# A change to a kernel

A Trainium2 kernel in raw Bass. Each change is traced through the code before it is run; then its result is given, and at the end why.

## The inputs

From the reference program:

~~~python
kernel_name = 'mk_decoder_postln_d1_seqx_r4_7d43ac'
~~~

The reference program's inputs, by name, type and shape:

~~~text
x: float32 [32, 256, 256]
ctx_1024: float32 [32, 256, 256]
mask_BxSxS2_bf0: bool [32, 256, 256]
L0_attn_lmlg: float32 [256]
L0_attn_theta: float32 [256]
L0_attn_last_conv_init: float32 [256]
L0_xattn_Wq: float32 [256, 256]
L0_xattn_bq: float32 [256]
L0_xattn_Wk: float32 [256, 256]
L0_xattn_bk: float32 [256]
L0_xattn_Wv: float32 [256, 256]
L0_xattn_bv: float32 [256]
L0_xattn_ln_g: float32 [256]
L0_xattn_ln_b: float32 [256]
L0_ffn_scale: float32 [256]
L0_ffn_centroids: float32 [8, 256]
L0_ffn_up_w: float32 [8, 256, 1024]
L0_ffn_down_w: float32 [8, 512, 256]
~~~

## The kernel

This version passes the check below. Parts that the changes do not touch are left out, as marked.

~~~python
import numpy as np
import concourse.bass as bass
from concourse import mybir
from contextlib import ExitStack
F32 = mybir.dt.float32
F32R = mybir.dt.float32r
BF16 = mybir.dt.bfloat16
U32 = mybir.dt.uint32
I32 = mybir.dt.int32
ALU = mybir.AluOpType
ACT = mybir.ActivationFunctionType
AX = mybir.AxisListType
P = 128
SEQ, TOK, C = 32, 256, 256
NCH = C // P
NTC = TOK // P
H = 16
DH = C // H
HPC = H // NCH
E, HID = 8, 512
HCH = HID // P
UPW, DNW = NCH * 2 * HID, HCH * C
LN_EPS, RMS_EPS = 1e-5, 1e-6
ROWW = C + 2
CAP = SEQ * TOK + P
PAD = E * CAP
NTILES = SEQ * TOK // P + E - 1
SETUP_DVE = 23
CENT_SQ = 20
PICK = 6
SLOT = 6
PARAMS = 11
BIAS = 18
UP_STEPS = 26
UP_PARTS = 4
HI_AT = {(SEQ - 3, 14): (0,), (SEQ - 2, 4): (1,), (SEQ - 2, 8): (4,), (SEQ - 1, 1): (2,), (SEQ - 1, 6): (3,)}
LO_AT = {(SEQ - 2, 3): (0,), (SEQ - 2, 10): (1,), (SEQ - 1, 3): (4,), (SEQ - 1, 8): (2,), (SEQ - 1, 13): (3,)}
PIECES = (0, 1, 4, 2, 3, 5, 6, 7)
EARLY = 12
LEAD = 13
UNROLL = 8
NOID = 1 << 20
STACK = 3 * DH
AUG = STACK + 1
TWO_PI_A = 6.28125
TWO_PI_B = float(np.float32(2 * np.pi - TWO_PI_A))
TWO_PI_C = float(np.float32(2 * np.pi - TWO_PI_A - TWO_PI_B))
ROUND = 1.5 * 2 ** 23
class Item:
    def __init__(self, i, k):
        self.i, self.k = i, k
        self.runtime = not isinstance(i, int)
    def __add__(self, d):
        return Item(self.i, self.k + d)
    def __sub__(self, d):
        return Item(self.i, self.k - d)
    def mod(self, m):
        return self.k % m
    def times(self, c, j=0):
        return self.i * (UNROLL * c) + (self.k * c + j) if self.runtime else self.k * c + j
    def uses(self, m):
        return self.i * (UNROLL // m) + (self.k // m + 1) if self.runtime else self.k // m + 1
    def edge(self):
        return not 5 <= self.k < SEQ - 3
    def within(self, lo, hi):
        return self.runtime or lo <= self.k < hi
def build(nc, x, ctx_in, lmlg, theta, last_conv, Wq, bq, Wk, bk, Wv, bv, ln_g, ln_b, ffn_scale, centroids, up_w, down_w, out):
    stack = ExitStack()
    with stack:
        def sb(name, shape, dt=F32):
            return stack.enter_context(nc.sbuf_tensor(name, shape, dt))
        def bank(name, scope=stack):
            return scope.enter_context(nc.psum_tensor(name, [P, 512], F32))
        def sem(name):
            return stack.enter_context(nc.semaphore(name))
        q_dram = nc.dram_tensor("q_pieces", (2, NCH, 2, P, TOK), F32)
        k_dram = nc.dram_tensor("k_pieces", (2, NCH, 2, P, TOK), F32)
        buckets = nc.dram_tensor("buckets", (PAD + P, ROWW), F32)
# ... lines 79 to 95 left out
        def sb1(name, shape, dt=F32):
            return phase1.enter_context(nc.sbuf_tensor(name, shape, dt))
# ... lines 98 to 104 left out
        k32 = sb1("k32", [P, NCH, TOK])
        q_hi = sb1("q_hi", [P, NCH, TOK], F32R)
        q_lo = sb1("q_lo", [P, NCH, TOK], F32R)
        k_hi = sb1("k_hi", [P, NCH, TOK], F32R)
        k_lo = sb1("k_lo", [P, NCH, TOK], F32R)
# ... lines 110 to 113 left out
        VW = DH + 1
        q_st0 = sb1("q_st0", [P, HPC, TOK], F32R)
        k_st0 = sb1("k_st0", [P, HPC, TOK], F32R)
        q_st1 = sb1("q_st1", [P, HPC, TOK], F32R)
        k_st1 = sb1("k_st1", [P, HPC, TOK], F32R)
        q_st, k_st = [q_st0, q_st1], [k_st0, k_st1]
        probs = sb1("probs", [P, 8, NTC, TOK])
        v_aug = sb1("v_aug", [P, 4, NTC, H * VW + 32 - VW])
# ... lines 122 to 143 left out
        before = sb1("before", [P, P], BF16)
# ... lines 145 to 148 left out
        neg_max = sb1("neg_max_sb", [P, 2, NTC, H])
        nm_row = sb1("nm_row", [HPC, TOK], F32R)
        lm_t, th_t, turns, angle, angle2 = (probs[:, k, 0, :] for k in range(5))
        trig = probs[:, 5]
# ... lines 153 to 179 left out
        def sb2(name, shape, dt=F32):
            return stack.enter_context(nc.sbuf_tensor(name, shape, dt))
# ... lines 182 to 185 left out
        names = """angles_in past_in params fill setup_pool setup_dve setup_act setup_pe pads ups ident_ok
            x_in0 x_in1 ctx_in0 ctx_in1 conv u_ok ln1 rstd1 x1_ok x1T_pe x1T_ok ctT_pe ctT_ok
            q_pe q_ok k_pe k_ok q_cut k_cut v_pe v_ok q_out0 q_out1 k_out0 k_out1 stack0 stack1 s_pe max_ok
            negT neg_ok neg_in0 neg_in1 t_pe exp_ok pv o_ev x_pe o_ok qn_pe qn_ok oq_ok lnx rstdx
            x1b_ok y_ok ln2 rstd2 x2_ok rms xw_ok offset nx_ok xnT_pe xnT_ok dist_pe pick rank_pe slot_ok
            id_ok scat0 scat1 pool_waits sp_waits dve_waits"""
        s = {n: sem(n) for n in names.split()}
        x_in, ctx_in_s, q_out, k_out, stack_in = ([s[a + "0"], s[a + "1"]] for a in ("x_in", "ctx_in", "q_out", "k_out", "stack"))
        neg_in, scat = [s["neg_in0"], s["neg_in1"]], [s["scat0"], s["scat1"]]
        def wait(eng, name, item, per=1, j=None):
            if not item.runtime and item.k >= SEQ:
                item, j = Item(0, SEQ - 1), per
            wait_value(eng, name, item.times(per, per if j is None else j))
        def wait_value(eng, name, v):
            sm = s[name] if isinstance(name, str) else name
            if isinstance(v, int):
                if v > 0:
                    eng.wait_ge(sm, v)
            else:
                eng.wait_ge(sm, v)
                after_register_wait(eng)
        def wait_ring(eng, sm, item, ring, per):
            if not item.runtime:
                while item.k >= SEQ:
                    item = item - ring
            wait_value(eng, sm, item.uses(ring) * per)
        def after_register_wait(eng):
            if eng.engine in (mybir.EngineType.Pool, mybir.EngineType.SP):
                eng.sem_inc(s["pool_waits" if eng.engine == mybir.EngineType.Pool else "sp_waits"], 1)
        def steps(eng, body, end=SEQ):
            for n in range(-2, end):
                body(Item(0, n))
        def active(item):
            return item.within(0, SEQ)
        x_v = x.rearrange("n (c p) d -> p (n c) d", p=P)
        c_v = ctx_in.rearrange("n (c p) d -> p (n c) d", p=P)
        def bcast(v):
            return v.rearrange("(a n) -> a n", a=1).to_broadcast([P, C])
        def experts():
            RING = 4
            MAIN = NTILES - EARLY
# ... lines 227 to 236 left out
            picked = sb2("picked", [1, MAIN, E])
            old = HPC * TOK + 8 * NTC * TOK + 4 * NTC * (H * VW + 32 - VW)
            sb2("beside_x1", [P, old - RING * ROWW - 2 * C - 4 * NCH * P - 2 * HID - 2 * HCH * P - 2 * C - 2 * DNW - 2 * MAIN * E])
            count = sb2("count", [1, E])
# ... lines 241 to 258 left out
            def const_wait(eng):
                if eng.engine in (mybir.EngineType.Pool, mybir.EngineType.SP):
                    eng.sem_inc(z["pool_waits" if eng.engine == mybir.EngineType.Pool else "sp_waits"], 1)
            def wait_value(eng, name, v):
                sm = z[name] if isinstance(name, str) else name
                if isinstance(v, int):
                    if v > 0:
                        eng.wait_ge(sm, v)
                else:
                    eng.wait_ge(sm, v)
                    const_wait(eng)
            def wait(eng, name, item, per=1, j=None):
                wait_value(eng, name, item.times(per, per if j is None else j))
            def wait_ring(eng, sm, item, ring, per):
                wait_value(eng, sm, item.uses(ring) * per)
            def steps(eng, body):
                loops = (NTILES - 2 - LEAD) // UNROLL
                for n in range(-2, LEAD):
                    body(Item(0, n))
                with eng.Fori(0, loops) as i:
                    for k in range(UNROLL):
                        body(Item(i, LEAD + k))
                for n in range(LEAD + UNROLL * loops, NTILES + 2):
                    body(Item(0, n))
            def is_step(t, k):
                return not t.runtime and t.k == k
            def active(item):
                return item.within(0, NTILES)
            def sync(sp):
                def tails(part):
                    sp.wait_ge(z["table"], 2)
                    for e in (2 * part, 2 * part + 1):
                        r = sp.value_load(tail_row[0:1, e:e + 1], min_val=0, max_val=PAD - P)
                        sp.dma_start(buckets[bass.ds(r, P), :], pad_row[:, :]).then_inc(z["tails"], 16)
                def load_down(d):
                    wait(sp, "y_pe", d - 2)
                    r = sp.value_load(tile_dn[0:1, bass.ds(d.times(1), 1)], min_val=0, max_val=(E - 1) * HCH)
                    sp.dma_start(dn_sb[:, d.mod(2)].rearrange("p (o n) -> p o n", o=HCH), dn_v[:, bass.ds(r, HCH), :]).then_inc(dn_in[d.mod(2)], 16)
                def step(t):
# ... lines 298 to 315 left out
                    for part in range(E // 2):
                        if is_step(n, 8 + part):
                            tails(part)
                sp.wait_ge(s["t_pe"], H * SEQ)
                sp.wait_ge(z["early"], EARLY_TABLE)
                for p in range(2):
# ... lines 322 to 364 left out
                def up(ps, xT, off):
                    terms = [(w, src, c) for c in range(NCH) for w, src in ((0, up_hi), (0, up_sb), (1, up_hi))]
                    for k, (w, src, c) in enumerate(terms):
                        last = t_.matmul(ps[:, :], xT[:, w, c * P:(c + 1) * P], src[:, bass.ds(off + c * 2 * HID, HID)],
                                         start=(k == 0), stop=(k == len(terms) - 1))
                    return last
# ... lines 371 to 411 left out
                def setup(ins):
                    done[0] += 1
                    ins.then_inc(z["early"], 1)
                    dve.wait_ge(z["early"], done[0])
# ... lines 416 to 442 left out
                def setup(ins):
                    done[0] += 1
                    ins.then_inc(z["table"], 1)
                    dve.wait_ge(z["table"], done[0])
# ... lines 447 to 513 left out
        with nc.Block() as block:
            @block.sync
            def _(sp):
                def load_x(item):
                    if not active(item):
                        return
                    p = item.mod(2)
                    wait(sp, "u_ok", item - 2)
                    sp.dma_start(xt[:, p], x_v[:, bass.ds(item.times(NTC), NTC), :]).then_inc(x_in[p], 16)
                def load_context(item):
                    if not active(item):
                        return
                    p = item.mod(2)
                    wait(sp, "ctT_pe", item - 2)
                    sp.dma_start(ct[:, p], c_v[:, bass.ds(item.times(NTC), NTC), :]).then_inc(ctx_in_s[p], 16)
                def send_neg(item, half):
                    if not active(item):
                        return
                    p = item.mod(2)
                    wait(sp, "neg_ok", item, 2, half + 1)
                    sp.dma_start(q_st[half][64 * p + STACK:64 * p + AUG, :, :].bitcast(F32),
                                 nm_row[:, :].bitcast(F32)).then_inc(neg_in[half], 16)
                def write_piece(item, dram, w, piece, out):
                    if active(item):
                        sp.dma_start(dram[item.mod(2), :, w].rearrange("o p t -> p o t"), piece[:, :, :].bitcast(F32))\
                            .then_inc(out[item.mod(2)], 16)
                def read_stack(item, half, st, dram, out, once, twice):
                    if not active(item):
                        return
                    p = item.mod(2)
                    b = 64 * p
                    wait_ring(sp, out[p], item, 2, 32)
                    wait(sp, "t_pe", item - 2, H, HPC * (half + 1))
                    pieces = dram[p, half].rearrange("w (c h) t -> (w c) h t", h=HPC)
                    sp.dma_start(st[half][b + once:b + once + DH, :, :].bitcast(F32), pieces[0:DH]).then_inc(stack_in[half], 16)
                    sp.dma_start(st[half][b + twice:b + twice + 2 * DH, :, :].bitcast(F32), pieces).then_inc(stack_in[half], 16)
                def read_q(item, half):
                    read_stack(item, half, q_st, q_dram, q_out, 0, DH)
                def read_k(item, half):
                    if item.k == 0:
                        sp.wait_ge(s["fill"], 3)
                    read_stack(item, half, k_st, k_dram, k_out, 2 * DH, 0)
                for dst, src in ((lm_t, lmlg), (th_t, theta)):
                    sp.dma_start(dst, bcast(src)).then_inc(s["angles_in"], 16)
                for c in range(NTC):
                    sp.dma_start(state[:, 0, c, :], bcast(last_conv)).then_inc(s["past_in"], 16)
                load_x(Item(0, 0))
                load_context(Item(0, 0))
                load_context(Item(0, 1))
                for dst, src in ((wq_sb, Wq), (wk_sb, Wk), (wv_sb, Wv)):
                    sp.dma_start(dst[:, :, :], src.rearrange("(o p) c -> p o c", p=P)).then_inc(s["params"], 16)
                for dst, src in ((bq_sb, bq), (bk_sb, bk), (scale_col, ffn_scale)):
                    sp.dma_start(dst[:, :], src.rearrange("(o p) -> p o", p=P), allow_slow_non_contiguous=True).then_inc(s["params"], 16)
                for dst, src in ((g_bc[:, :], ln_g), (b_bc[:, :], ln_b), (scale_bc[:, :], ffn_scale)):
                    sp.dma_start(dst, bcast(src)).then_inc(s["params"], 16)
                sp.dma_start(bv_bc, bcast(bv)).then_inc(s["params"], 16)
                sp.dma_start(cent, centroids).then_inc(s["params"], 16)
                def write_keys(item):
                    if active(item):
                        wait(sp, "k_ok", item, 4, 2)
                    write_piece(item, k_dram, 0, k_hi, k_out)
                    if active(item):
                        wait(sp, "k_cut", item)
                    write_piece(item, k_dram, 1, k_lo, k_out)
                def ups(k):
                    for part in range(k * E * UP_PARTS // UP_STEPS, (k + 1) * E * UP_PARTS // UP_STEPS):
                        e, n = part // UP_PARTS, UPW // UP_PARTS
                        row, col = divmod(part % UP_PARTS * n, 2 * HID)
                        at = part * n
                        sp.dma_start(up_sb[:, at:at + n].bitcast(F32), up_w[e, row * P:(row + 1) * P, col:col + n]).then_inc(s["ups"], 16)
                def step(t):
                    nxt, kv = t + 1, t + 2
                    load_x(t + 3)
                    load_context(t + 4)
                    send_neg(t - 1, 1)
                    if t.k == -2:
                        write_keys(kv)
                    if active(nxt):
                        for half in range(2):
                            wait(sp, stack_in[half], nxt - 2, 64)
                        wait(sp, "q_ok", nxt, 4, 2)
                    write_piece(nxt, q_dram, 0, q_hi, q_out)
                    read_k(nxt, 0)
                    if active(nxt):
                        wait(sp, "q_cut", nxt)
                    write_piece(nxt, q_dram, 1, q_lo, q_out)
                    read_q(nxt, 0)
                    if t.k > -2:
                        write_keys(kv)
                    send_neg(t, 0)
                    if 0 <= t.k < UP_STEPS:
                        ups(t.k)
                    read_q(nxt, 1)
                    read_k(nxt, 1)
                steps(sp, step, SEQ + 1)
                sync2(sp)
            @block.gpsimd
            def _(pool):
                g = nc.gpsimd
                g.memset(ones_bf[:, :], 1.0).then_inc(s["setup_pool"], 1)
                g.memset(ident[:, :], 0.0).then_inc(s["ident_ok"], 1)
                pool.wait_ge(s["ident_ok"], 1)
# ... lines 616 to 644 left out
                def conv_products(item):
                    if not active(item):
                        return
                    wait(pool, "conv", item - 1, 5)
                    if item.k == 1:
                        wait(pool, "x1_ok", item - 1, 2)
                    g.tensor_tensor(by_re[:, :, :, :], state[:, 0].unsqueeze(1).to_broadcast(both), pair_b, ALU.mult).then_inc(s["conv"], 1)
                def conv_real(item):
                    if not active(item):
                        return
                    wait(pool, "conv", item, 5, 1)
                    wait(pool, "u_ok", item - 1)
                    g.tensor_tensor(state[:, 0], by_re[:, 1], state[:, 1], ALU.subtract).then_inc(s["conv"], 1)
                def conv_imag(item, j):
                    if not active(item):
                        return
                    if j == 0:
                        wait(pool, "conv", item, 5, 2)
                        g.tensor_tensor(state[:, 1], state[:, 1], re_b, ALU.mult).then_inc(s["conv"], 1)
                    else:
                        wait(pool, "conv", item, 5, 3)
                        g.tensor_tensor(state[:, 1], state[:, 1], by_re[:, 0], ALU.add).then_inc(s["conv"], 1)
                def conv_input(item):
                    if not active(item):
                        return
                    wait_ring(pool, x_in[item.mod(2)], item, 2, 16)
                    wait(pool, "conv", item, 5, 4)
                    g.tensor_tensor(state[:, 0], state[:, 0], xt[:, item.mod(2)], ALU.add).then_inc(s["conv"], 1)
                def rstd(item, ready, per, mv, rs, done):
                    if not active(item):
                        return
                    wait(pool, ready, item, per)
                    g.tensor_scalar(rs[:, 0], mv[:, :, 1], LN_EPS, None, ALU.add).then_inc(s[done], 1)
                    wait(pool, done, item, 2, 1)
                    g.tensor_tensor(rs[:, 1], rs[:, 0], neg_half[:, :].to_broadcast([P, NTC]), ALU.pow).then_inc(s[done], 1)
# ... lines 680 to 692 left out
                def weigh(item):
                    if not active(item):
                        return
                    wait(pool, "x2_ok", item, 2)
                    wait(pool, "nx_ok", item - 1, 2)
                    g.tensor_tensor(xw[:, :, :], row[:, item.mod(2), :, 0:C], scale_bc[:, :].unsqueeze(1).to_broadcast([P, NTC, C]),
                                    ALU.mult).then_inc(s["xw_ok"], 1)
                def scatter(item):
                    if not active(item):
                        return
                    p = item.mod(2)
                    wait(pool, "slot_ok", item, SLOT)
                    wait(pool, "id_ok", item)
                    wait(pool, "rms", item, 4)
                    for c in range(NTC):
                        g.indirect_dma_start(out=buckets[:, :], out_offset=bass.IndirectOffsetOnAxis(ap=slot[:, p, c:c + 1], axis=0),
                                             in_=row[:, p, c, :], in_offset=None, bounds_check=PAD - 1,
                                             oob_is_err=False).then_inc(scat[p], 16)
                def offset(item):
                    if not active(item):
                        return
                    wait(pool, "nx_ok", item, 2)
                    wait(pool, "pick", item - 1, PICK, 2)
                    g.tensor_tensor(dist[:, 0], cent_norm[:, :].unsqueeze(1).to_broadcast([P, NTC, E]),
                                    nx[:, :].unsqueeze(2).to_broadcast([P, NTC, E]), ALU.add).then_inc(s["offset"], 1)
                def cut(item, src, hi, lo, ready, done, out):
                    if not active(item):
                        return
                    wait(pool, ready, item, 4)
                    wait_ring(pool, out[(item - 1).mod(2)], item - 1, 2, 32)
                    g.tensor_tensor(lo[:, :, :], src, hi[:, :, :].bitcast(F32), ALU.subtract).then_inc(s[done], 1)
                def add_bias(a):
                    if not active(a):
                        return
                    wait(pool, "x1_ok", a, 2)
                    wait(pool, "x1T_pe", a)
                    g.tensor_tensor(x1[:, a.mod(4)], x1[:, a.mod(4)], b_bc[:, :].unsqueeze(1).to_broadcast([P, NTC, C]),
                                    ALU.add).then_inc(s["x1b_ok"], 1)
                def root_x(a):
                    rstd(a, "lnx", 4, mvx, rsx, "rstdx")
                def root_2(a):
                    rstd(a, "ln2", 4, mv2, rs2, "rstd2")
                def step(t):
                    n, a, b = t + 1, t - 2, t - 3
                    first = t.k < 0
                    if first:
# ... lines 739 to 742 left out
                    if n.k > 0:
                        cut(n, q32[:, :, :], q_hi, q_lo, "q_ok", "q_cut", q_out)
                    offset(b)
                    conv_real(t + 3)
# ... lines 747 to 784 left out
            def _(act):
# ... lines 786 to 795 left out
                a_.activation(trig[:, 1], angle2, ACT.Sin).then_inc(s["setup_act"], 1)
                for half in range(2):
                    a_.activation(k_st[half][:, :, :].rearrange("p h t -> p (h t)"),
                                  ones_bf[:, 0:1].to_broadcast([P, HPC * TOK]), ACT.Copy).then_inc(s["fill"], 1)
                def neg_round(item, half, b):
                    wait(act, "negT", item, 2, half + 1)
                    wait_value(act, neg_in[1 - half], item.times(16, 16 * half))
                    a_.activation(nm_row[:, :], M_ps[b][0:HPC, 0:TOK], ACT.Copy).then_inc(s["neg_ok"], 1)
                def upper(e):
                    if e == 0:
                        act.wait_ge(s["ups"], 16 * E * UP_PARTS)
                        act.wait_ge(s["u_ok"], SEQ)
                        act.wait_ge(s["conv"], 5 * SEQ)
                    if e == 1:
                        act.wait_ge(s["ctT_pe"], SEQ)
                    if e == 2:
                        act.wait_ge(s["q_pe"], 2 * SEQ)
                        act.wait_ge(s["v_pe"], 2 * SEQ)
                        act.wait_ge(s["qn_pe"], SEQ)
                        act.wait_ge(s["q_cut"], SEQ)
                        act.wait_ge(s["k_cut"], SEQ)
                    if e == 3:
                        for p in range(2):
                            act.wait_ge(q_out[p], 32 * SEQ // 2)
                            act.wait_ge(k_out[p], 32 * SEQ // 2)
                    if e == 4:
                        act.wait_ge(s["x1_ok"], 2 * SEQ)
                    if e == 5:
                        act.wait_ge(s["t_pe"], H * SEQ - HPC)
                    if e == 7:
                        act.wait_ge(s["t_pe"], H * SEQ)
                    at = slice(e * UPW, (e + 1) * UPW)
                    a_.activation(up_hi[:, at], up_sb[:, at].bitcast(F32), ACT.Copy).then_inc(z["up_hi"], 1)
                def copy_sums(item, pair):
                    wait(act, "pv", item, 4, 2 * pair + 2)
                    if pair == 0:
                        wait(act, "x_pe", item - 1, 2)
                    a_.activation(oT[:, 2 * pair:2 * pair + 2, :].rearrange("p g t -> p (g t)"), O_ps[:, :], ACT.Copy).then_inc(s["o_ev"], 1)
                def copy_context(item):
                    if not active(item):
                        return
                    wait(act, "ctT_pe", item)
                    wait(act, "v_pe", item - 1, 2)
                    a_.activation(ctT[:, :, :].rearrange("p o t -> p (o t)"), M_ps[0][:, :], ACT.Copy).then_inc(s["ctT_ok"], 1)
                def copy_values(item):
                    if not active(item):
                        return
                    wait(act, "v_pe", item, 2)
                    wait(act, "pv", item - 4, 4)
                    a_.activation(v_aug[:, item.mod(4), :, 0:H * VW].rearrange("p k (h w) -> p k h w", w=VW)[:, :, :, 0:DH],
                                  M_ps[1][:, :].rearrange("p (k h w) -> p k h w", k=NTC, w=DH), ACT.Relu).then_inc(s["v_ok"], 1)
                def exponentials(prv, h):
                    if not active(prv):
                        return
                    wait(act, "t_pe", prv, H, h + 1)
                    if h % 4 == 0:
                        used = prv.times(4, h // 4 - 1) if h >= 8 else (prv - 1).times(4, h // 4 + 3)
                        wait_value(act, "pv", used)
                    a_.activation(probs[:, h % 8].rearrange("p k t -> p (k t)"), T_ps[h % 2][:, :], ACT.Exp,
                                  scale=DH ** -0.5).then_inc(s["exp_ok"], 1)
                def copy_rows(b, at):
                    if not active(b):
                        return
                    wait(act, "xnT_pe", b)
                    wait(act, "dist_pe", b - 1)
                    a_.activation(xnT[:, :, :].rearrange("p o t -> p (o t)"), M_ps[at][:, :], ACT.Copy).then_inc(s["xnT_ok"], 1)
                def squares(b):
                    if not active(b):
                        return
                    wait(act, "xw_ok", b)
                    wait(act, "rms", b, 4)
                    wait(act, "offset", b - 1)
                    for c in range(NTC):
                        if c:
                            wait(act, "nx_ok", b, 2, 1)
                        a_.activation(junk[:, :], xw[:, c], ACT.Square, scale=row[:, b.mod(2), c, C:C + 1],
                                      accum_out=nx[:, c:c + 1]).then_inc(s["nx_ok"], 1)
# ... lines 873 to 893 left out
                def between(t):
                    i, j, k = last3
                    if is_step(t, 0):
                        copy_rows(j, 2)
                        squares(j)
                    if is_step(t, 2):
                        squares(k)
                        copy_rows(k, 0)
                def step(t):
                    prv, n, kv, a, b = t - 1, t + 1, t + 2, t - 2, t - 3
                    for h in range(H):
# ... lines 905 to 919 left out
                            copy_context(kv + 1)
                        if h == 4 and t.k == -1:
                            copy_values(kv - 1)
                            copy_context(kv)
                        if h == 1 and active(prv):
                            neg_round(prv, 1, 2)
                        if h == 9 and active(t):
                            neg_round(t, 0, 0)
                        if h == 2 and active(a):
                            copy_sums(a, 1)
                        if h == 3:
                            if active(n):
                                wait(act, "q_pe", n, 2)
                                wait(act, "qn_pe", n - 1)
                                wait_ring(act, q_out[(n - 1).mod(2)], n - 1, 2, 32)
                                for dst in (q_hi, q32):
                                    for c in range(NCH):
                                        a_.activation(dst[:, c], M_ps[0][:, c * TOK:(c + 1) * TOK], ACT.Relu,
                                                      bias=bq_sb[:, c:c + 1]).then_inc(s["q_ok"], 1)
                        if h == 7 and active(kv):
                            wait(act, "k_pe", kv, 2)
                            wait(act, "k_cut", kv - 1)
                            wait_ring(act, k_out[(kv - 1).mod(2)], kv - 1, 2, 32)
                            for dst in (k_hi, k32):
                                for c in range(NCH):
                                    a_.activation(dst[:, c], M_ps[1][:, c * TOK:(c + 1) * TOK], ACT.Relu,
                                                  bias=bk_sb[:, c:c + 1]).then_inc(s["k_ok"], 1)
                        if h == 3:
                            copy_rows(b, 2)
                        if h == 13 and t.k != -2:
                            copy_values(kv)
# ... lines 951 to 960 left out
            def _(pe):
                t_ = nc.tensor
                pe.wait_ge(s["ident_ok"], 2)
                def centroid_flip():
                    wait(pe, "qn_ok", Item(0, 0))
                    for c in range(NCH):
                        last = t_.transpose(M_ps[2][:, c * E:(c + 1) * E], cent[:, c * P:(c + 1) * P], ident[0:E, 0:E])
                    last.then_inc(s["setup_pe"], 1)
                def centroid_norms():
                    pe.wait_ge(s["setup_dve"], CENT_SQ)
                    for c in range(NCH):
                        last = t_.matmul(M_ps[2][:, 64:64 + E], ones_r[:, :].bitcast(F32), cent_sq[:, c, :], start=(c == 0), stop=(c == NCH - 1))
                    last.then_inc(s["setup_pe"], 1)
                def flip(dst, src):
                    for oc in range(NCH):
                        for tc in range(NTC):
                            last = t_.transpose(dst[:, oc * TOK + tc * P:oc * TOK + (tc + 1) * P], src[:, tc, oc * P:(oc + 1) * P], ident[:, :])
                    return last
                def neg_flip(item, half, b):
                    wait(pe, "max_ok", item, H, HPC * (half + 1))
                    for c in range(NTC):
                        last = t_.transpose(M_ps[b][0:HPC, c * P:(c + 1) * P], neg_max[:, item.mod(2), c, half * HPC:(half + 1) * HPC], ident[:, :])
                    last.then_inc(s["negT"], 1)
                def weighted_sum(item, grp):
                    wait(pe, "exp_ok", item, H, 4 * grp + 4)
                    if grp == 0:
                        wait(pe, "v_ok", item)
                    wait_value(pe, "o_ev", item.times(2, grp // 2))
                    for kc in range(NTC):
                        for j in range(4):
                            h = 4 * grp + j
                            last = t_.matmul(O_ps[32 * j:32 * j + 32, (grp % 2) * TOK:(grp % 2 + 1) * TOK],
                                             v_aug[:, item.mod(4), kc, h * VW:h * VW + 32], probs[:, h % 8, kc, :],
                                             start=(kc == 0), stop=(kc == NTC - 1))
                    last.then_inc(s["pv"], 1)
                def project(dst, w, xT, oc):
                    for ic in range(NCH):
                        last = t_.matmul(dst[:, oc * TOK:(oc + 1) * TOK], w[:, ic, oc * P:(oc + 1) * P], xT[:, ic, :],
                                         start=(ic == 0), stop=(ic == NCH - 1))
                    return last
# ... lines 1001 to 1012 left out
                                         start=False, stop=(c == NTC - 1 and ic == NCH - 1))
                    last.then_inc(s["v_pe"], 1)
                def flip_context(item):
                    if not active(item):
                        return
                    wait_ring(pe, ctx_in_s[item.mod(2)], item, 2, 16)
                    wait(pe, "neg_ok", item - 3, 2, 1)
                    if (item - 3).edge():
                        wait(pe, "q_ok", item - 2, 4)
                        wait(pe, "o_ok", item - 5, 4)
                    flip(M_ps[0], ct[:, item.mod(2)]).then_inc(s["ctT_pe"], 1)
                def scores(cur, h):
                    if not active(cur):
                        return
                    if h % HPC == 0:
                        wait(pe, stack_in[h // HPC], cur, 64)
                    wait_value(pe, "max_ok", cur.times(H, h - 1))
                    base = 64 * cur.mod(2)
                    for c in range(NTC):
                        last = t_.matmul(S_ps[h % 2][:, c * TOK:(c + 1) * TOK], q_st[h // HPC][base:base + STACK, h % HPC, c * P:(c + 1) * P],
                                         k_st[h // HPC][base:base + STACK, h % HPC, :], start=True, stop=True)
                    last.then_inc(s["s_pe"], 1)
                def transposed_scores(prv, h):
                    if not active(prv):
                        return
                    if h % HPC == 0:
                        wait(pe, neg_in[h // HPC], prv, 16)
                    wait_value(pe, "exp_ok", prv.times(H, h - 1))
                    base = 64 * prv.mod(2)
                    for c in range(NTC):
                        last = t_.matmul(T_ps[h % 2][:, c * TOK:(c + 1) * TOK], k_st[h // HPC][base:base + AUG, h % HPC, c * P:(c + 1) * P],
                                         q_st[h // HPC][base:base + AUG, h % HPC, :], start=True, stop=True)
                    last.then_inc(s["t_pe"], 1)
                def flip_sums(a, c):
                    for g4 in range(H // 4):
                        last = t_.transpose(M_ps[1 - c][:, g4 * P:(g4 + 1) * P], oT[:, g4, c * P:(c + 1) * P], ident[:, :])
                    last.then_inc(s["x_pe"], 1)
                def distances(b):
                    wait(pe, "xnT_ok", b)
                    for c in range(NTC):
                        for oc in range(NCH):
                            last = t_.matmul(M_ps[2][:, c * E:(c + 1) * E], xnT[:, oc, c * P:(c + 1) * P], centT[:, oc, :],
                                             start=(oc == 0), stop=(oc == NCH - 1))
                    last.then_inc(s["dist_pe"], 1)
                def ranks(b):
                    wait(pe, "pick", b, PICK)
                    r0, r1, tot = 64, 64 + E, 64 + 2 * E
                    t_.matmul(M_ps[2][:, r0:r0 + E], before[:, :], onehot_bf[:, 0, :], start=True, stop=True)
                    t_.matmul(M_ps[2][:, r1:r1 + E], before[:, :], onehot_bf[:, 1, :], start=True, stop=False)
                    t_.matmul(M_ps[2][:, r1:r1 + E], ones_bf[:, :], onehot_bf[:, 0, :], start=False, stop=True)
                    t_.matmul(M_ps[2][:, tot:tot + E], ones_bf[:, :], onehot_bf[:, 0, :], start=True, stop=False)
                    t_.matmul(M_ps[2][:, tot:tot + E], ones_bf[:, :], onehot_bf[:, 1, :], start=False, stop=True)\
                        .then_inc(s["rank_pe"], 1)
                def flip_rows(b, at):
                    wait(pe, "x2_ok", b, 2)
                    flip(M_ps[at], row[:, b.mod(2)]).then_inc(s["xnT_pe"], 1)
                def keep_busy(n, ps):
                    for _ in range(n):
                        t_.matmul(ps[:, 0:P], ident[:, :], ident[:, :], start=True, stop=True)
                def drain():
                    i, j, k = last3
                    def pair(h):
                        transposed_scores(k, h)
                        transposed_scores(k, h + 1)
# ... lines 1077 to 1129 left out
                def step(t):
                    cur, prv, n, kv, a, b = t, t - 1, t + 1, t + 2, t - 2, t - 3
                    for h in range(H):
                        if t.k == -1 and h == 4:
# ... lines 1134 to 1144 left out
                        if h % 2 == 0:
                            for head in (h, h + 1):
                                scores(cur, head)
                                transposed_scores(prv, head)
                        if h == 0 and t.k == -2:
# ... lines 1150 to 1160 left out
                        if h == 2 and kv.k == 0:
                            pe.wait_ge(s["params"], PARAMS * 16)
                            pe.wait_ge(s["setup_pool"], 12)
                        if h == 3 and cur.k == 0:
                            centroid_flip()
                        if h == 9 and cur.k == 0:
                            centroid_norms()
                        if h in (2, 3) and active(n):
# ... lines 1169 to 1194 left out
                        if h == 4 and t.k == -1:
                            for half in range(NTC):
                                values(kv - 1, half)
                            wait(pe, "q_ok", n, 4)
                            flip_context(kv)
# ... lines 1200 to 1209 left out
                        if h == 9:
                            if active(cur):
                                wait(pe, "o_ok", a, 4)
                                if t.edge():
                                    wait(pe, "q_ok", n, 4)
                                    wait(pe, "ctT_ok", kv)
                                neg_flip(cur, 0, 0)
                        if h in (11, 12) and t.k != -2:
                            values(kv, h - 11)
# ... lines 1219 to 1239 left out
            def _(dve):
                v = nc.vector
                done = [0]
                def setup(ins):
                    done[0] += 1
                    ins.then_inc(s["setup_dve"], 1)
                    dve.wait_ge(s["setup_dve"], done[0])
# ... lines 1247 to 1275 left out
                def bias_pieces():
                    dve.wait_ge(s["params"], PARAMS * 16)
                    for k in range(3):
                        at = slice(32 * k, 32 * k + 1)
                        setup(v.tensor_copy(bv_cut[at, :].rearrange("p (c d) -> p c d", c=NTC), bv_bc[at, :].unsqueeze(1).to_broadcast([1, NTC, C])))
                        if k < 2:
                            setup(v.tensor_copy(bv_bf, bv_bc))
                            setup(v.tensor_tensor(bv_bc, bv_bc, bv_bf, ALU.subtract))
                    assert done[0] == BIAS
                def centroids_scaled():
                    dve.wait_ge(s["setup_pe"], 1)
                    ctv = centT[:, :, :].rearrange("p o e -> p (o e)")
                    setup(v.tensor_scalar(ctv, M_ps[2][:, 0:NCH * E], -2.0, None, ALU.mult))
                    setup(v.scalar_tensor_tensor(cent_sq[:, :, :].rearrange("p o e -> p (o e)"), ctv, 0.25, ctv, ALU.mult, ALU.mult))
                    assert done[0] == CENT_SQ
                    for o_ in range(NCH):
                        setup(v.tensor_scalar(centT[:, o_], centT[:, o_], scale_col[:, o_:o_ + 1], None, ALU.mult))
                def centroids_squared():
                    dve.wait_ge(s["setup_pe"], 2)
                    setup(v.tensor_copy(cent_norm[:, :], M_ps[2][:, 64:64 + E]))
                    assert done[0] == SETUP_DVE
                def first_cuts():
                    wait(dve, "q_ok", Item(0, 0), 4)
                    v.tensor_tensor(q_lo[:, :, :], q32[:, :, :], q_hi[:, :, :].bitcast(F32), ALU.subtract).then_inc(s["q_cut"], 1)
                def first_key_cut():
                    wait(dve, "k_ok", Item(0, 0), 4)
                    v.tensor_tensor(k_lo[:, :, :], k32[:, :, :], k_hi[:, :, :].bitcast(F32), ALU.subtract).then_inc(s["k_cut"], 1)
                def stats(item, src, st, name):
                    for c in range(NTC):
                        v.bn_stats(st[:, c], src[:, c]).then_inc(s[name], 1)
                def moments(item, st, mv, name):
                    wait(dve, name, item, 4, 2)
                    dve.sem_inc(s["dve_waits"], 1)
                    for c in range(NTC):
                        v.bn_aggr(mv[:, c], st[:, c]).then_inc(s[name], 1)
                def maxima(cur, h):
                    if not active(cur):
                        return
                    wait(dve, "s_pe", cur, H, h + 1)
                    if h == 0:
                        wait(dve, "negT", cur - 2, 2)
                    v.tensor_reduce(neg_max[:, cur.mod(2), :, h], S_ps[h % 2][:, :].rearrange("p (c t) -> p c t", c=NTC),
                                    AX.X, ALU.max, negate=True).then_inc(s["max_ok"], 1)
                def step(t):
                    cur, prv, nn, a, b = t, t - 1, t + 2, t - 2, t - 3
                    if t.k == -2:
                        first_state()
                    for h in range(H):
                        if h % 2 == 0:
                            maxima(cur, h)
                            maxima(cur, h + 1)
                        if h == 0 and active(nn):
                            wait(dve, "x1_ok", nn - 1, 2)
# ... lines 1329 to 1408 left out
                def lower(e):
                    dve.wait_ge(z["up_hi"], PIECES.index(e) + 1)
                    at = slice(e * UPW, (e + 1) * UPW)
                    v.tensor_tensor(up_sb[:, at], up_sb[:, at].bitcast(F32), up_hi[:, at].bitcast(F32), ALU.subtract).then_inc(z["lo_dve"], 1)
                def write_rows(b):
                    wait(dve, "rstd2", b, 2)
                    wait_ring(dve, scat[b.mod(2)], b - 2, 2, 16 * NTC)
                    for c in range(NTC):
                        v.tensor_scalar(row[:, b.mod(2), c, 0:C], y2[:, c], mv2[:, c, 0:1], rs2[:, 1, c:c + 1],
                                        ALU.subtract, ALU.mult).then_inc(s["x2_ok"], 1)
                    v.tensor_copy(row[:, b.mod(2), :, C + 1].bitcast(I32), ids[:, b.k]).then_inc(s["id_ok"], 1)
                def add_first(a):
                    wait(dve, "rstdx", a, 2)
                    wait(dve, "x1b_ok", a)
                    for c in range(NTC):
                        wait(dve, "y_ok", a, 4, c + 1)
                        v.scalar_tensor_tensor(y2[:, c], y1[:, c], rsx[:, 1, c:c + 1], x1[:, a.mod(4), c],
                                               ALU.mult, ALU.add).then_inc(s["y_ok"], 1)
                def attended(a):
                    for c in range(NTC):
                        for stage in range(2):
                            divide(a, c, stage)
                    for c in range(NTC):
                        add_queries(a, c)
                    wait(dve, "oq_ok", a, 2)
                    stats(a, oq, stx, "lnx")
                    moments(a, stx, mvx, "lnx")
                def normed(a):
                    add_first(a)
                    wait(dve, "y_ok", a, 4)
                    stats(a, y2, st2, "ln2")
                    moments(a, st2, mv2, "ln2")
# ... lines 1441 to 1483 left out
                def divide(a, c, stage):
                    src = M_ps[1 - c][:, :].rearrange("p (h w) -> p h w", w=32)
                    if stage == 0:
                        wait(dve, "x_pe", a, 2, c + 1)
                        v.reciprocal(rden[:, c], src[:, :, DH]).then_inc(s["o_ok"], 1)
                    else:
                        wait(dve, "o_ok", a, 4, 2 * c + 1)
                        v.tensor_tensor(o[:, c].rearrange("p (h w) -> p h w", w=DH), src[:, :, 0:DH],
                                        rden[:, c].unsqueeze(2).to_broadcast([P, H, DH]), ALU.mult).then_inc(s["o_ok"], 1)
                def add_queries(a, c):
                    if c == 0:
                        wait(dve, "qn_ok", a)
                    wait(dve, "o_ok", a, 4, 2 * c + 2)
                    v.tensor_tensor(oq[:, c].rearrange("p (o h w) -> p o h w", o=NCH, h=HPC),
                                    o[:, c].rearrange("p (o h w) -> p o h w", o=NCH, h=HPC),
                                    qn[:, a.mod(4), c].rearrange("p (o w h) -> p o h w", o=NCH, h=HPC),
                                    ALU.add).then_inc(s["oq_ok"], 1)
                def gain(a, c):
                    wait(dve, "lnx", a, 4, 3 + c)
                    v.scalar_tensor_tensor(y1[:, c], oq[:, c], mvx[:, c, 0:1], g_bc[:, :],
                                           ALU.subtract, ALU.mult).then_inc(s["y_ok"], 1)
# ... lines 1505 to 1550 left out
TABLE = 21
EARLY_TABLE = 18
_INS = ["x", "ctx_1024", "L0_attn_lmlg", "L0_attn_theta", "L0_attn_last_conv_init", "L0_xattn_Wq", "L0_xattn_bq",
        "L0_xattn_Wk", "L0_xattn_bk", "L0_xattn_Wv", "L0_xattn_bv", "L0_xattn_ln_g", "L0_xattn_ln_b",
        "L0_ffn_scale", "L0_ffn_centroids", "L0_ffn_up_w", "L0_ffn_down_w"]
_BY_CHANNEL = {"L0_xattn_Wq", "L0_xattn_bq", "L0_xattn_Wk", "L0_xattn_bk"}
def kernel(**inputs):
# ... lines 1558 to 1561 left out
    for name in _INS:
# ... lines 1563 to 1568 left out
        args.append(nc.dram_tensor(f"in_{name}", a.shape, mybir.dt.from_np(a.dtype), kind="ExternalInput").ap())
    args.append(nc.dram_tensor("out_0", (SEQ, TOK, C), F32, kind="ExternalOutput").ap())
# ... lines 1571 to 1574 left out
~~~

## The check

Each version is built for the chip and then run in the instruction-level simulator with its race detector on. The run must end, and the outputs must be finite and agree with the reference within bounds. A version can fail by a data race, a semaphore race, a deadlock, NaN or inf, wrong values, a read of memory that it has not written, or a refusal by the build. The simulator fills memory that was never written with NaN and refuses most reads of bytes that still belong to an earlier tile. The race detector takes semaphore waits and drains, with what follows from them, as order. Queue order serves between TensorE's matmuls and transposes, except in the row-tile case below; on another engine it does not order a compute instruction's write after an earlier compute instruction's read, whatever the distance. It also counts as data races, when nothing orders them, two engines on one PSUM bank and 32-partition quadrant, reads included; two matmuls from different row tiles of one tiling mode into one bank and quadrant; and two Pool instructions in which different Q7 cores both read or both write the same 16 partitions, the cores being counted from each operand's start partition. A wait on an engine's compute instruction covers its earlier compute instructions. Most reads of SBUF or PSUM bytes last written under another tensor's name are refused, padding included.

## Change 1, to the kernel above

~~~diff
--- before.py
+++ after.py
@@ -42,6 +42,7 @@
 NOID = 1 << 20
 STACK = 3 * DH
 AUG = STACK + 1
+STACKED = (16 * 5, 16 * 4)
 TWO_PI_A = 6.28125
 TWO_PI_B = float(np.float32(2 * np.pi - TWO_PI_A))
 TWO_PI_C = float(np.float32(2 * np.pi - TWO_PI_A - TWO_PI_B))
@@ -547,6 +548,16 @@
                     pieces = dram[p, half].rearrange("w (c h) t -> (w c) h t", h=HPC)
                     sp.dma_start(st[half][b + once:b + once + DH, :, :].bitcast(F32), pieces[0:DH]).then_inc(stack_in[half], 16)
                     sp.dma_start(st[half][b + twice:b + twice + 2 * DH, :, :].bitcast(F32), pieces).then_inc(stack_in[half], 16)
+                def write_q(item, w, piece):
+                    if active(item):
+                        sp.dma_start(q_dram[item.mod(2), 1, w], piece[:, 1, :].bitcast(F32)).then_inc(q_out[item.mod(2)], 16)
+                def send_q(item):
+                    if not active(item):
+                        return
+                    b = 64 * item.mod(2)
+                    wait(sp, "t_pe", item - 2, H, HPC)
+                    for at, piece in ((0, q_hi), (DH, q_hi), (2 * DH, q_lo)):
+                        sp.dma_start(q_st[0][b + at:b + at + DH, :, :].bitcast(F32), piece[:, 0, :].bitcast(F32)).then_inc(stack_in[0], 16)
                 def read_q(item, half):
                     read_stack(item, half, q_st, q_dram, q_out, 0, DH)
                 def read_k(item, half):
@@ -590,14 +601,14 @@
                         write_keys(kv)
                     if active(nxt):
                         for half in range(2):
-                            wait(sp, stack_in[half], nxt - 2, 64)
+                            wait(sp, stack_in[half], nxt - 2, STACKED[half])
                         wait(sp, "q_ok", nxt, 4, 2)
-                    write_piece(nxt, q_dram, 0, q_hi, q_out)
+                    write_q(nxt, 0, q_hi)
                     read_k(nxt, 0)
                     if active(nxt):
                         wait(sp, "q_cut", nxt)
-                    write_piece(nxt, q_dram, 1, q_lo, q_out)
-                    read_q(nxt, 0)
+                    write_q(nxt, 1, q_lo)
+                    send_q(nxt)
                     if t.k > -2:
                         write_keys(kv)
                     send_neg(t, 0)
@@ -720,6 +731,8 @@
                         return
                     wait(pool, ready, item, 4)
                     wait_ring(pool, out[(item - 1).mod(2)], item - 1, 2, 32)
+                    if lo is q_lo:
+                        wait(pool, stack_in[0], item - 1, STACKED[0])
                     g.tensor_tensor(lo[:, :, :], src, hi[:, :, :].bitcast(F32), ALU.subtract).then_inc(s[done], 1)
                 def add_bias(a):
                     if not active(a):
@@ -815,6 +828,7 @@
                         act.wait_ge(s["q_cut"], SEQ)
                         act.wait_ge(s["k_cut"], SEQ)
                     if e == 3:
+                        act.wait_ge(stack_in[0], STACKED[0] * SEQ)
                         for p in range(2):
                             act.wait_ge(q_out[p], 32 * SEQ // 2)
                             act.wait_ge(k_out[p], 32 * SEQ // 2)
@@ -932,6 +946,7 @@
                                 wait(act, "q_pe", n, 2)
                                 wait(act, "qn_pe", n - 1)
                                 wait_ring(act, q_out[(n - 1).mod(2)], n - 1, 2, 32)
+                                wait(act, stack_in[0], n - 1, STACKED[0])
                                 for dst in (q_hi, q32):
                                     for c in range(NCH):
                                         a_.activation(dst[:, c], M_ps[0][:, c * TOK:(c + 1) * TOK], ACT.Relu,
@@ -1025,7 +1040,7 @@
                     if not active(cur):
                         return
                     if h % HPC == 0:
-                        wait(pe, stack_in[h // HPC], cur, 64)
+                        wait(pe, stack_in[h // HPC], cur, STACKED[h // HPC])
                     wait_value(pe, "max_ok", cur.times(H, h - 1))
                     base = 64 * cur.mod(2)
                     for c in range(NTC):
~~~

### Trace

1. The diff, hunk by hunk.
- Hunk 1 adds `STACKED = (80, 64)`, the per-item totals of `stack_in[0]` and `stack_in[1]`.
- Hunk 2 adds `write_q` (chunk 1 of `q_hi` or `q_lo` to `q_dram[p, 1, w]`, +16 on `q_out[p]`) and `send_q` (three SBUF-to-SBUF DMAs from chunk 0 into `q_st[0]`, +16 each on `stack_in[0]`, behind a `t_pe` wait).
- Hunk 3, SP `step`: the `stack_in` wait uses `STACKED[half]`, `write_piece` for q becomes `write_q`, `read_q(nxt, 0)` becomes `send_q(nxt)`.
- Hunk 4: Pool `cut` for `q_lo` waits on `stack_in[0]` for item − 1.
- Hunk 5: ACT `upper(3)` waits for `stack_in[0]` ≥ 2560.
- Hunk 6: ACT waits on `stack_in[0]` for n − 1 before writing `q_hi` and `q32`.
- Hunk 7: PE `scores` waits with `STACKED[h // HPC]`.

2. Counts. Per item, `stack_in[0]` gets `read_k(nxt, 0)` 32 plus `send_q` 48, which is 80. `stack_in[1]` keeps `read_q` 32 plus `read_k` 32, which is 64. `q_out[p]` still gets two DMAs per item, so the waits at 32 per use stand. `wait(eng, sm, item, 80)` means 80k + 80: item 0 gives 80, item 31 gives 2560 = `STACKED[0] * SEQ`. All counts are reachable.

3. Shape and layout. The source `piece[:, 0, :]` is [128, 256], partition index c·8 + h as the old rearrange `"w (c h) t -> (w c) h t"` reads it. The destination is [16, 8, 256]: partition c, head h. In flat order both run c, h, t over 32768 elements, so the mapping equals the old round trip. The old `read_q` had `once=0, twice=DH`: rows 0..15 hi, 16..31 hi, 32..47 lo. `send_q` uses `(0, q_hi), (DH, q_hi), (2 * DH, q_lo)`, the same rows. Both sides are bitcast to F32, so there is no cast on the SP queue, and each side takes its partitions from dim 0. `send_neg` also pairs unequal shapes ([8, 256] into [1, 8, 256]); the Trainium skill does not say how the builder treats [128, 256] into [16, 8, 256], so this stays a small open risk.

4. Sources ready? `send_q(nxt)` follows `wait(sp, "q_ok", nxt, 4, 2)` (both `q_hi` chunks) and `wait(sp, "q_cut", nxt)` on the same sequencer. Chunk 0 of both tensors was written under these names by ACT and by `cut` or `first_cuts`. `q_dram[p, 0]` is no longer written, and its only printed reader, `read_q(nxt, 0)`, is gone. Closed.

5. Destination free? Rows 64p..64p+47 of `q_st[0]` were last read for item − 2 by `transposed_scores` heads 0..7, which come after the `scores` of that item on TensorE. `wait(sp, "t_pe", item - 2, H, HPC)` is 16(k − 2) + 8, equal to the old `HPC * (half + 1)` for half 0. `send_neg` writes row 64p + 48, which is disjoint.

6. Sources overwritten early? ACT writing `q_hi` of n now waits for 80n, and Pool writing `q_lo` of n waits for 80n, which covers all three DMAs of n − 1. `upper(3)` covers the last item. Which `up_hi` pieces alias `q_hi` and `q_lo` lies in lines left out; the new wait sits beside the `q_out` waits that guarded the same reads.

7. The removed block. `read_q(nxt, 0)` carried `wait_ring(sp, q_out[p], item, 2, 32)` and the `t_pe` wait. The second is kept. The first is still made by `read_q(nxt, 1)` before `q_dram[p, 1]` is read, but later in the step: after `write_keys(kv)`, `send_neg(t, 0)` and `ups`. Write-after-read on `q_dram[p, 1]` from item − 2 is held by `wait(sp, stack_in[1], nxt - 2, 64)`. On `k_dram`, `write_keys(kv)` overwrites the slot read for item t; it follows `q_ok` of t + 1, and ACT reaches that only past the new wait at 80(t + 1). Half 1 of that slot is ordered as before only if nothing came through the `q_out` wait, and a DMA issued by SP carries only what SP had already waited for, so nothing is lost there.

8. Can a wait on `stack_in[0]` be met by mixed increments? The Trainium skill, "DMA: Bandwidth & Descriptors", warns that two DMAs in flight on one semaphore can fill each other's count. The question is whether a DMA of item n can be issued before the count 80n is known complete. SP's own wait covers only `nxt - 2`, that is 80(n − 1). The first increment of item n is `read_k(nxt, 0)`, after `wait(sp, "q_ok", nxt, 4, 2)`. ACT increments `q_ok` of n after `wait(act, stack_in[0], n - 1, 80)`, so every increment of item n follows a passed wait at 80n. For n = 1: ACT passes 80, writes `q_hi`, SP sees `q_ok` ≥ 6, then issues. The value 80n is therefore reached only by items up to n − 1, for ACT, Pool, PE and SP alike. Pool or PE arriving late see a larger value, but all of items ≤ n − 1 have landed by then. Closed by the hunk 6 line.

9. `q_out` likewise: `write_q(n)` goes to `q_out[n % 2]` after `q_ok` of n, and ACT had waited for `q_out` of n − 2, of that parity, one item earlier. Unchanged in structure.

10. Deadlock, first trips. SP t = −2: `write_keys(0)`, nxt inactive. ACT t = −1, h = 3, n = 0: the new wait is 0, skipped. SP t = −1: `q_ok` ≥ 2, `write_q`, `read_k(0, 0)` (fill ≥ 3, `k_out[0]` ≥ 32), `q_cut` ≥ 1 from DVE, `send_q(0)` with `t_pe` value −24, skipped; count 80. ACT t = 0, n = 1 waits for 80, which needs only work from earlier steps. Pool `cut(1)` waits for `q_ok` ≥ 8, which already implies 80.

11. Deadlock, middle and end. ACT step 10, h = 3 waits for 880, from SP step 9. SP step 9 up to `send_q(10)` needs `send_neg(8, 1)` (ACT step 9, h = 1), `q_ok` of 10 (ACT step 9, h = 3), `k_out` of 10 (SP step 8), `q_cut` of 10 (Pool step 9), `t_pe` ≥ 136 (heads 0..7 of item 8, PE step 9), and `load_x(12)`, `load_context(13)` needing `u_ok` of 10 and `ctT_pe` of 11. ACT step 9 already consumes `ctT_pe` of 11 or later in `copy_context`. PE step 10 waits for the same 880 at h = 0, and ACT's `wait(act, "q_pe", n, 2)` needs PE step 10, h = 3. The new ACT wait is thus implied by one it already made. `upper(3)` runs at `(SEQ - 1, 6)`, step 31; 2560 comes from SP step 30, and PE step 31 needs it at h = 0 too. The call sites of `upper` and parts of the steps are left out.

12. Weighing. No printed line gives a fault: counts, row layout, read and write order and progress all close. The riskiest new access is the DMA read of `q_hi` and `q_lo` chunk 0 against the next item's writes, closed by `wait(act, stack_in[0], n - 1, STACKED[0])` and the matching wait in `cut`. The remaining risks are the builder's handling of the unequal DMA shapes and aliasing in unseen lines. The version is expected to pass.

Verdict before the run: it passes the check (chance of passing: 82 in 100).

### Result

The version failed with a data race.

~~~text
RaceCondition: Single-core race (core 0)
WRITE(k_pieces) without proper synchronization with prior op READ(k_pieces) that updates stack1 to 48, but this WRITE only waited on stack1 >= 0. Both are SDMA packets (numbered per (queue, engine) ring, over the whole run, in the order their producers registered them): prior is packets on HWDGE queue of SP (qSPDynamicHW) engines 0,1,2,3,4,5,6,7,8,9,10,11,12,13,14,15 (#35 on engine 0); current is packets on HWDGE queue of SP (qSPDynamicHW) engines 0,1,2,3,4,5,6,7,8,9,10,11,12,13,14,15 (#46 on engine 0): the two DMAs spray these bytes over their engines differently (or the simulator does not kn [cut]
Prior Instruction I-101 :  SP DMACopy wait:S[k_out0]>=32 out=[dt.float32@k_st1_set+65536:[[2048, 16], [1, 2048]]] in=[dt.float32@k_pieces_set+65536:[[2048, 16], [1, 2048]]] queue=qSPDynamicHW mode=Copy oob_is_err=True cce_op=AluOpType.bypass single_packet=False ant_dge_precooked=True  update:S[stack1]+=16
Current Instruction I-118 :  SP DMACopy wait:S[k_ok]>=10 out=[dt.float32@k_pieces_set:[[256, 128], [65536, 2], [1, 256]]] in=[dt.float32@k_hi_set:[[512, 128], [256, 2], [1, 256]]] queue=qSPDynamicHW mode=Copy oob_is_err=True cce_op=AluOpType.bypass single_packet=False ant_dge_precooked=True  update:S[k_out0]+=16
~~~

## Trying a fix

The current write waits for `k_ok` 10 = 4·2 + 2: `write_keys` of item 2, at t = 0, into slot 0 of `k_dram`. The prior read brings `stack1` to 48: `read_q(nxt, 1)` of item 0 gives 32, then comes the first DMA of `read_k(nxt, 1)`, at t = −1. The message is cut inside its remark on engines. SP's wait for `nxt - 2` is still 0 here. Before the change, `read_q(nxt, 0)` waited for `q_out` of item 1: those DMAs followed the reads on the same 16 rings, so their completed writes ordered the reads. Replacing it with `send_q(nxt)` moved that wait behind `write_keys(kv)`; step 7 wrongly calls this harmless. The repair must order both half-1 reads of item t first; waiting for `stack_in[1]` covers those.

~~~diff
--- before.py
+++ after.py
@@ -611,4 +611,5 @@
                     send_q(nxt)
                     if t.k > -2:
+                        wait(sp, stack_in[1], t, STACKED[1])
                         write_keys(kv)
                     send_neg(t, 0)
~~~

At t = 0 the wait is for 64, which includes the read that made 48; at t = −1 it is 0 and skipped. The increments come from DMAs that SP issued one step earlier, so no new circular wait arises, and item t + 1 adds to `stack_in[1]` only later. Half 0 is covered by ACT's wait at 80(t + 1). Another order that ran through the moved `q_out` wait is the remaining, smaller risk. Chance of passing: 86 in 100.

The patched version passed the check.

The run confirms that waiting for `stack_in[1]` of item t before `write_keys(kv)` orders the half-1 reads, and that no second race was hidden behind them; the patched version was not run on a chip. The patch cures the fault. The same count also holds the `write_keys` DMAs back until the half-1 q reads have landed, since they share the semaphore.

## Why change 1 failed

The rule is stated in the Trainium skill, "DMA: Bandwidth & Descriptors": a completed later descriptor implies that earlier reads on its ring have finished, but nothing orders DMAs across engines. Before the change, SP's wait for the full `q_out[1]` count covered every ring that carried the reads.

By that page a chip has the same unordered pair in the failing version and could load item 2's keys for item 0. How often is not run.

The trace in hindsight. Step 7 reached the place and closed it wrongly: "a DMA issued by SP carries only what SP had already waited for, so nothing is lost there." It left out that a DMA's completion also shows that earlier reads on its rings are done, and it never named a wait ordering the half-1 read before the overwrite.

Listing the waits ahead of `write_keys(2)` would have shown the gap. SP's own `stack_in[1]` wait is one item too old. ACT and Pool gained waits on `stack_in[0]` only. The one printed wait at 64 for item 0 in step 0 is PE's, at h = 8, while `k_ok` comes from ACT's h = 7.

The half-0 argument of step 7 holds, and the counts in steps 2, 10 and 11 recount correctly. Step 12's claim that "read and write order" closes is false. The DMA shapes that step 3 left open were no obstacle: the patched version passed with them.

To carry over. When a change removes or delays a wait on a DMA completion in an issuing queue, take every DMA issued between the wait's old and new place, or after its old place where the wait is gone, and name what orders it after earlier DMA reads of its destination: for example a wait, or one ring that carries both the read and the write of the same bytes. The removed wait may have been covering other tensors' reads queued earlier on the same rings.
